# A change to a kernel

A Trainium2 kernel in raw Bass. Each change is traced through the code before it is run; then its result is given, and at the end why.

## The inputs

The reference program's inputs, by name, type and shape:

~~~text
L0_attn_x: float32 [2, 2048, 256]
L0_attn_ln1_w: float32 [256]
L0_attn_ln1_b: float32 [256]
L0_attn_q_w: float32 [64, 256]
L0_attn_q_b: float32 [64]
L0_attn_k_w: float32 [64, 256]
L0_attn_k_b: float32 [64]
L0_attn_v_w: float32 [256, 256]
L0_attn_v_b: float32 [256]
L0_attn_o_w: float32 [256, 256]
L0_attn_o_b: float32 [256]
L0_attn_ln2_w: float32 [256]
L0_attn_ln2_b: float32 [256]
L0_attn_f1_w: float32 [1024, 256]
L0_attn_f1_b: float32 [1024]
L0_attn_f2_w: float32 [256, 1024]
L0_attn_f2_b: float32 [256]
L0_ffn_gate_w: float32 [8, 256]
L0_ffn_w1: float32 [8, 1024, 256]
L0_ffn_b1: float32 [8, 1024]
L0_ffn_w2: float32 [8, 256, 1024]
L0_ffn_b2: float32 [8, 256]
L0_c: float32 [2, 256]
L0_wmod: float32 [256, 1536]
~~~

## The kernel

This version passes the check below. Parts that the changes do not touch are left out, as marked.

~~~python
from contextlib import ExitStack
import numpy as np
import concourse.bass as bass
from concourse import mybir
F32 = mybir.dt.float32
F32R = mybir.dt.float32r
BF16 = mybir.dt.bfloat16
I32 = mybir.dt.int32
U32 = mybir.dt.uint32
ALU = mybir.AluOpType
ACT = mybir.ActivationFunctionType
AX_X = mybir.AxisListType.X
P = 128
LN_EPS = 1e-5
ATTN_EPS = 1e-6
DVE_ROUND = 52
# ... lines 17 to 24 stand in the diff
    MH = H // P
    E = w1.shape[0]
    T = B * N
    TT = 2
    NT = B * TT
    GB = TT * P
    GW = NT * P
    NG = N // GB
    NF = wqk.shape[-1] // 2
# ... lines 34 to 43 left out
    with ExitStack() as ctx:
        def sb(name, shape, dt=F32):
            return ctx.enter_context(nc.sbuf_tensor(name, shape, dt))
# ... lines 47 to 57 left out
        wqk_hi, wqk_lo = (sb(f"wqk_{s}", [P, KD, 2 * NF], F32R) for s in ("hi", "lo"))
        wvo_hi, wvo_lo = (sb(f"wvo_{s}", [P, KD, D], F32R) for s in ("hi", "lo"))
        up_hi_both = sb("up_hi", [P, 2, KD, H], F32R)
# ... lines 61 to 63 left out
        up_hi, up_lo, down_hi, down_lo = ([both[:, s_] for s_ in (0, 1)]
                                          for both in (up_hi_both, up_lo_both, down_hi_both, down_lo_both))
        FFN = 1
        raw_up = sb("raw_up", [P, KD, H])
        raw_down = sb("raw_down", [P, MH, D])
        gate_sb = sb("gate_sb", [P, KD, E])
        mod = sb("mod", [P, B, 6, D])
        SA, CA, GA, SB_, CB, GATE_B = range(6)
        b2_all = mod[:, :, 0:4, :]
        ob_bc = sb("ob_bc", [P, D])
# ... lines 74 to 81 stand in the diff
        b1_cur = sb("b1_cur", [P, MH])
        b2_cur = sb("b2_cur", [P, D])
        ones = sb("ones", [P, P])
# ... lines 85 to 91 left out
        xa = sb("xa", [P, NT, D])
# ... lines 93 to 100 left out
        elu = sb_marked("elu", [P, GW])
# ... lines 102 to 110 left out
        h2 = sb("h2", [P, NT, D])
# ... lines 112 to 159 left out
        wmod_raw = sb_over("wmod_raw", [P, KD, 6 * D], "act_lo")
        first_up = sb_over("first_up", [P, KD, H], "up_lo")
# ... lines 162 to 166 left out
        v_raw = x2[:, 0:2, :]
        o_raw = x2[:, 2:4, :]
        wqk_raw = res[:, 0, :].rearrange("p (k n) -> p k n", k=KD)
        wvo_raw = hob[:, 0:2, :]
        rep = sb_over("rep", [P, 8, P], "xt2_hi")
        cvec = sb("cvec", [P, KD, B])
        csig = sb("csig", [P, KD, B])
        TP = [bank("tp0"), bank("tp1")]
# ... lines 175 to 181 stand in the diff
        ATTENDED = ((0, 0, AT[0]), (1, 0, AT[2]), (0, 1, AT[1]), (1, 1, TP[0]))
        up_bank = {TWO: [FF[0], FF[1], AT[0], AT[1]], THREE: [FF[0], FF[1], AT[0]]}
        y_bank = [YP, AT[2], AT[1]]
        s = {}
        def S(name):
# ... lines 187 to 194 stand in the diff
                t1_lo t2_lo h_ready hob_ready xn1_ready elu_min qk_ready
                v_ready act_split gap_ready picked_ready pos_ready weights_ready masked h2_ready state_ready xn2_ready middle_ready
# ... lines 197 to 206 left out
        NORM_A, NORM_1, NORM_2, NORM_B = range(4)
# ... lines 208 to 214 left out
        def group_of(src, b, g):
            return src.rearrange("b (g t p) d -> b g p t d", t=TT, p=P)[b, g]
# ... lines 217 to 239 left out
        @block.sync
        def _(sp):
# ... lines 242 to 259 stand in the diff
            sp.dma_start(b1_all[:], b1).then_inc(s["ld_ffn"], 16)
            sp.dma_start(first_up[:], w1[0].rearrange("(k p) n -> p k n", p=P)).then_inc(s["ld_first"], 16)
            def load_x(n):
                sp.wait_ge(s["xn1_ready"], n * B)
                sp.wait_ge(s["hob_ready"], n)
                for b in range(B):
                    sp.dma_start(xa[:, TT * b:TT * b + TT, :], group_of(x, b, n)).then_inc(s["x_loaded"], 16)
            def load_residual(a):
                sp.wait_ge(s["x2_ready"], a * B)
                for b in range(B):
                    sp.dma_start(xr[:, TT * b:TT * b + TT, :], group_of(x, b, a)).then_inc(s["xr_loaded"], 16)
            def load_last_residual():
                sp.wait_ge(s["xn1_ready"], NG * B)
                sp.wait_ge(s["hob_ready"], NG)
                for b in range(B):
                    sp.dma_start(xa[:, TT * b:TT * b + TT, :], group_of(x, b, NG - 1)).then_inc(s["xr_last"], 16)
            def store_x2(f):
                sp.wait_ge(s["x2_ready"], f * B + B)
                for b in range(B):
                    sp.dma_start(group_of(out, b, f), x2[:, TT * b:TT * b + TT, :]).then_inc(s["x2_stored"], 16)
            load_x(1)
            sp.wait_ge(s["wprep"], 4)
# ... lines 282 to 347 left out
        def _(pe):
            def product(dst, lhs, rhs, chunks):
# ... lines 350 to 354 left out
                    pe.matmul(dst, lh, rl, start=False, stop=False)
                    last = pe.matmul(dst, ll, rh, start=False, stop=(k == chunks - 1))
# ... lines 357 to 394 stand in the diff
                                         vec[:, LN2B.start + k:LN2B.start + k + 1], start=(k == 0), stop=(k == KD - 1))
                last.then_inc(s["ffn_bias_mm"], 1)
            def transpose_group(src, banks, done, tiles=WHOLE):
                for k in range(KD):
                    for t in range(tiles.start, tiles.stop):
                        last = pe.transpose(banks[k][:, P * t:P * t + P], src[:, t, P * k:P * k + P], ident[:])
                    last.then_inc(s[done], 1)
# ... lines 402 to 408 stand in the diff
                transpose_group(xn1, TP, "t1_done")
# ... lines 410 to 448 left out
            def ffn_up(f, chunks, first=False):
                for m in chunks:
                    if m < 2:
                        if not first:
                            pe.wait_ge(s["ff2_read"], f * NT - NT + m + 1)
                    else:
                        pe.wait_ge(s["gelu_done"], f * MH + m - 1)
                    hid = slice(P * m, P * m + P)
                    product(FF[m % 2][:], lambda k: (up_hi[FFN][:, k, hid], up_lo[FFN][:, k, hid]),
                            lambda k: (xt2_hi[:, k, :], xt2_lo[:, k, :]), KD).then_inc(s["ff1_done"], 1)
            def ffn_down(f, tiles):
                for t in tiles:
# ... lines 461 to 463 left out
                    for m in range(MH):
                        if t == 0:
                            pe.wait_ge(s["act_split"], f * MH + m + 1)
                        first, last = m == 0, m == MH - 1
# ... lines 468 to 510 left out
            def rows_back(u):
                pe.wait_ge(s["rows_loaded"], u * 16 + TWO * 16)
                pe.wait_ge(s["rt_lo_done"], u)
                for k in range(KD):
                    for t in range(TWO):
                        last = pe.transpose(TP[0][:, P * (TWO * k + t):P * (TWO * k + t) + P],
                                            rows[:, t, P * k:P * k + P], ident[:])
                last.then_inc(s["rt_done"], TWO)
            def iteration(i, A, F, G, NEXT, first=False):
# ... lines 520 to 528 stand in the diff
                    queries_keys(i)
                    values(i)
                if F:
# ... lines 532 to 557 left out
                if G:
# ... lines 559 to 573 stand in the diff
                    pe.wait_ge(s["t3_copied"], LAST * KD)
                    rows_back(AHEAD_U[0])
                if F:
# ... lines 577 to 589 stand in the diff
            iteration(NG - 1, True, True, True, False)
# ... lines 591 to 679 left out
        def _(act):
            steps = [0]
            def step(ins):
                steps[0] += 1
                ins.then_inc(s["act_step"], 1)
# ... lines 685 to 690 stand in the diff
                act.wait_ge(s[SHIFTED[kind]], n + 1)
                for t in range(NT):
                    last = act.activation(dst[:, t, 0:D], src[:, t, 0:D], ACT.Identity, bias=shift[kind][:, t:t + 1],
                                          scale=rstd[kind][:, t:t + 1])
# ... lines 695 to 697 left out
            def norm_h(n, u_read=0):
                act.wait_ge(s["t1_done"], n * KD)
                if u_read:
                    act.wait_ge(s["h3_ready"], u_read[0])
                normed(NORM_1, n, xa, xn1)
# ... lines 703 to 722 stand in the diff
                    act.activation(hi[:, k, :], banks[k][:], ACT.Copy).then_inc(s[sem_out], 1)
# ... lines 724 to 733 left out
            def iteration(i, A, F, G, NEXT, first=False):
                if A:
                    act.wait_ge(s["qk_done"], i + 1)
# ... lines 737 to 744 stand in the diff
                if F:
                    gelu(i - 1, range(2, 3))
                if A:
                    act.wait_ge(s["kt_done"], i + 1)
# ... lines 749 to 754 stand in the diff
                    head(h3t, TP, "t3_done", "t3_copied", (i - 2) * KD)
                if F:
                    gelu(i - 1, range(5, 8))
# ... lines 758 to 786 stand in the diff
            iteration(NG - 1, True, True, True, False)
# ... lines 788 to 792 left out
            def relus_ahead(u):
                act.wait_ge(s["l2_done"], u)
                banks = up_bank[THREE]
                for m in range(MH):
                    src = banks[m % len(banks)][:, 0:P * TWO]
# ... lines 798 to 803 left out
            def expert_tile(u, width):
                if width == THREE:
                    act.wait_ge(s["rt_done"], u + THREE)
                    act.activation(rt_hi[:, :, TWO * P:THREE * P], TP[1][:, 0:KD * P].rearrange("p (k n) -> p k n", k=KD),
                                   ACT.Copy).then_inc(s["rt_hi_done"], 1)
                act.wait_ge(s["l2_done"], u)
                banks = up_bank[width]
                for m in range(MH):
                    src = banks[m % len(banks)][:, 0:P * width]
# ... lines 813 to 836 left out
            with experts(act) as e:
                pairs, odd, units = expert(act, e)
                act.wait_ge(s["up_loaded"], e * 16 + 16)
                act.activation(other(up_hi_both, e), raw_up[:], ACT.Copy).then_inc(s["up_hi_ready"], 1)
# ... lines 841 to 847 left out
        def _(dve):
            steps = [0]
            base = [0]
            def step(ins, n=1):
                steps[0] += n
                ins.then_inc(s["dve_step"], n)
            def settle():
                dve.wait_ge(s["dve_step"], base[0] + steps[0])
# ... lines 856 to 862 stand in the diff
            step(V.memset(neg_half[:], -0.5))
# ... lines 864 to 868 left out
            dve.wait_ge(s["silu_e"], 1)
            step(V.tensor_scalar(csig[:], csig[:], 1.0, None, ALU.add))
            settle()
            step(V.reciprocal(csig[:], csig[:]))
# ... lines 873 to 888 stand in the diff
                settle()
# ... lines 890 to 901 left out
            def scale(kind, dst, src, shift_row, tiles):
                for t in range(tiles.start, tiles.stop):
                    last = V.scalar_tensor_tensor(dst[:, t, 0:D], src[:, t, 0:D], rstd[kind][:, t:t + 1],
                                                  mod[:, t // TT, shift_row, :], ALU.mult, ALU.add)
                last.then_inc(s[APPLIED[kind]], 1)
            def stats_x(n):
                dve.wait_ge(s["x_loaded"], n * 32 + 32)
                dve.wait_ge(s["rstd_a_ready"], n)
                moments(NORM_A, xa, WHOLE)
            def centre_x(n):
                dve.wait_ge(s["ve_a_ready"], n * NT + NT)
                centre(NORM_A, xa, xa, CA, WHOLE)
            def h_of(n):
                dve.wait_ge(s["rstd_a_ready"], n + 1)
                settle()
                scale(NORM_A, xa, xa, SA, WHOLE)
            def stats_h(n):
                dve.wait_ge(s["h_ready"], n + 1)
                norm_stats(NORM_1, n, xa)
# ... lines 921 to 936 left out
            def modulate(rows_, one_plus, shift_row, done):
# ... lines 938 to 941 left out
                for b in range(B):
                    part = rows_[:, TT * b:TT * b + TT, 0:D]
                    last = V.tensor_tensor(part, part, mod[:, b, shift_row:shift_row + 1, :].broadcast_to([P, TT, D]),
# ... lines 945 to 958 stand in the diff
                settle()
                step(V.tensor_scalar(scratch, scratch, 1.0, None, ALU.subtract))
                settle()
                step(V.tensor_tensor(g, g, scratch, ALU.mult))
# ... lines 963 to 1017 stand in the diff
                    V.tensor_tensor(lo[:, k, :], banks[k][:], hi[:, k, :].bitcast(F32), ALU.subtract) \
# ... lines 1019 to 1027 left out
            def values_out(a):
                dve.wait_ge(s["kv_done"], a * TT)
                for b in range(B):
                    dve.wait_ge(s["v_done"], a * B + b + 1)
                    V.tensor_tensor(val[:, TT * b:TT * b + TT, 0:D], AT[1 + b][:].rearrange("p (t n) -> p t n", t=TT),
                                    bvo_bc[:, None, :].broadcast_to([P, TT, D]), ALU.add).then_inc(s["v_ready"], 1)
            def split_act(f, chunks):
                for m in chunks:
                    dve.wait_ge(s["gelu_done"], f * MH + m + 1)
                    V.tensor_tensor(act_lo[:, m, :], gelu_ring[:, m % RING, :], act_hi[:, m, :].bitcast(F32),
                                    ALU.subtract).then_inc(s["act_split"], 1)
# ... lines 1039 to 1094 left out
            def attended(a):
# ... lines 1096 to 1104 left out
                for b, t, bk in ATTENDED:
                    row = TT * b + t
                    last = V.scalar_tensor_tensor(h2[:, row, :], bk[:, 0:D], rden[:, row:row + 1], hob[:, row, :],
                                                  ALU.mult, ALU.add)
                last.then_inc(s["h2_ready"], 1)
            def middle_state(a):
                dve.wait_ge(s["kv_done"], a * TT + 1)
                dve.wait_ge(s["state_ready"], a)
                V.tensor_tensor(middle[:], state[:], carry_bank, ALU.add).then_inc(s["middle_ready"], 1)
            def carry_state(a):
                dve.wait_ge(s["kv_done"], a * TT + TT)
                dve.wait_ge(s["middle_ready"], a + 1)
                V.tensor_tensor(state[:], middle[:], carry_bank, ALU.add).then_inc(s["state_ready"], 1)
            def tile_out(f, t):
                dve.wait_ge(s["ff2_done"], f * NT + t + 1)
                V.tensor_tensor(x2[:, t, :], down_bank[t][:, 0:D], res[:, t, :], ALU.add).then_inc(s["ff2_read"], 1)
# ... lines 1121 to 1125 left out
            def add_residual(f, b, x_rows):
                dve.wait_ge(s["ff2_read"], f * NT + TT * b + TT)
# ... lines 1128 to 1135 left out
                V.tensor_tensor(x2[:, part, :], x2[:, part, :], x_rows[:, part, :], ALU.add).then_inc(s["x2_ready"], 1)
            def iteration(i, A, F, G, NEXT, first=False):
                if G:
# ... lines 1139 to 1149 stand in the diff
                    elu_max(i)
                    values_out(i)
                if G:
# ... lines 1153 to 1161 stand in the diff
                    mask(i)
# ... lines 1163 to 1170 stand in the diff
                    dve.wait_ge(s["first_hi"], 1)
# ... lines 1172 to 1190 stand in the diff
                if F and A:
                    split_act(i - 1, range(5, 6))
# ... lines 1193 to 1202 left out
                if A:
                    stats_2(i)
# ... lines 1205 to 1211 stand in the diff
                    dve.wait_ge(s["first_hi"], 2)
# ... lines 1213 to 1220 stand in the diff
                    rest(xt2_hi, xt2_lo, [AT[1], AT[2]], "t2_hi", "t2_lo", i)
                if F and A:
                    add_residual(i - 1, 0, xr if NEXT else xr_late)
# ... lines 1224 to 1233 left out
            def rows_rest(u):
                dve.wait_ge(s["rt_hi_done"], u + TWO)
                V.tensor_tensor(rt_lo[:, :, 0:TWO * P], TP[0][:].rearrange("p (k n) -> p k n", k=KD),
                                rt_hi[:, :, 0:TWO * P].bitcast(F32), ALU.subtract).then_inc(s["rt_lo_done"], TWO)
# ... lines 1238 to 1240 left out
            def third_rest(u):
                dve.wait_ge(s["rt_hi_done"], u + THREE)
                V.tensor_tensor(rt_lo[:, :, TWO * P:THREE * P], TP[1][:, 0:KD * P].rearrange("p (k n) -> p k n", k=KD),
                                rt_hi[:, :, TWO * P:THREE * P].bitcast(F32), ALU.subtract).then_inc(s["rt_lo_done"], 1)
            def splits(u, width, chunks):
                for m in chunks:
                    dve.wait_ge(s["relu_done"], u * MH + width * (m + 1))
                    V.tensor_tensor(r_lo[:, m, 0:P * width], r_ring[:, m, 0:P * width],
                                    r_hi[:, m, 0:P * width].bitcast(F32), ALU.subtract).then_inc(s["r_split"], width)
# ... lines 1250 to 1402 left out
        def _(pool):
# ... lines 1404 to 1406 left out
            def step(ins):
                steps[0] += 1
                ins.then_inc(s["pool_step"], 1)
            def settle():
                pool.wait_ge(s["pool_step"], base[0] + steps[0])
# ... lines 1412 to 1441 left out
            def power(kind, n):
                pool.wait_ge(s[NORMED[kind]], n * B)
                pool.wait_ge(s[VE[kind]], n * NT + NT)
                alone(pool)
                step(G_.tensor_scalar(shift[kind][:], mv[kind][:, :, 0], -1.0, None, ALU.mult))
                step(root(kind))
                settle()
                G_.tensor_tensor(shift[kind][:], shift[kind][:], rstd[kind][:], ALU.mult).then_inc(s[SHIFTED[kind]], 1)
# ... lines 1450 to 1472 left out
            def load_up(e):
                G_.dma_start(raw_up[:], w1[e].rearrange("(k p) n -> p k n", p=P)).then_inc(s["up_loaded"], 16)
            def load_down(e):
                G_.dma_start(raw_down[:], w2[e].rearrange("(m p) n -> p m n", p=P)).then_inc(s["down_loaded"], 16)
            def iteration(i, A, F, G, NEXT, first=False):
# ... lines 1478 to 1480 left out
                if F:
# ... lines 1482 to 1494 stand in the diff
            pool.wait_ge(s["dve_step"], 8)
# ... lines 1496 to 1507 stand in the diff
                G_.indirect_dma_start(out.rearrange("b n d -> (b n) d"),
                                      bass.IndirectOffsetOnAxis(ap=skip_u[:, 0:1], axis=0),
                                      pad_rows[:, t, 0:D], None, bounds_check=T - 1, oob_is_err=False,
                                      compute_op=ALU.add).then_inc(s["summed"], 16)
# ... lines 1512 to 1519 left out
            def sum_rows(u, width):
                for t in range(width):
                    pool.wait_ge(s["y_ready"], u + t + 1)
                    alone(pool)
                    G_.indirect_dma_start(out.rearrange("b n d -> (b n) d"),
                                          bass.IndirectOffsetOnAxis(ap=tok_u[:, t:t + 1], axis=0),
                                          y[:, t, :], None, bounds_check=T - 1, oob_is_err=False,
                                          compute_op=ALU.add).then_inc(s["summed"], 16)
# ... lines 1528 to 1561 left out
def kernel(**inputs):
    import concourse.bacc as bacc
    from concourse.bass_utils import run_bass_kernel_spmd
    def given(name):
        return np.asarray(inputs["L0_" + name])
    def columns(v, n=P):
        return v.reshape(-1, n).T
    layout = {
        "x": given("attn_x"),
# ... lines 1571 to 1587 stand in the diff
        "w1": given("ffn_w1").transpose(0, 2, 1),
        "b1": given("ffn_b1").reshape(8, 8, P).transpose(2, 0, 1),
        "w2": given("ffn_w2").transpose(0, 2, 1),
# ... lines 1591 to 1602 left out
~~~

## The check

Each version is built for the chip and then run in the instruction-level simulator with its race detector on. The run must end, and the outputs must be finite and agree with the reference within bounds. A version can fail by a data race, a semaphore race, a deadlock, NaN or inf, wrong values, a read of memory that it has not written, or a refusal by the build. The simulator fills memory that was never written with NaN and refuses most reads of bytes that still belong to an earlier tile. The race detector takes semaphore waits and drains, with what follows from them, as order. Queue order serves between TensorE's matmuls and transposes, except in the row-tile case below; on another engine it does not order a compute instruction's write after an earlier compute instruction's read, whatever the distance. It also counts as data races, when nothing orders them, two engines on one PSUM bank and 32-partition quadrant, reads included; two matmuls from different row tiles of one tiling mode into one bank and quadrant; and two Pool instructions in which different Q7 cores both read or both write the same 16 partitions, the cores being counted from each operand's start partition. A wait on an engine's compute instruction covers its earlier compute instructions. Most reads of SBUF or PSUM bytes last written under another tensor's name are refused, padding included.

## Change 1, to the kernel above

~~~diff
--- before.py
+++ after.py
@@ -17,8 +17,8 @@
 POOL_ROUND = 8
 DOWN_HEADS = 4
 EARLY = 2
-def adaln_moe_program(nc, x, c, wmod, wqk, qk_b, ln1_w, ln1_b, v_w, v_b, o_w, o_b, ln2_w, ln2_b,
-                      f1, f1_b, f2, f2_b, gate, w1, b1, w2, b2, out):
+AWAKE = 10
+def adaln_moe_program(nc, x, c, wmod, wqk, vecs, v_w, o_w, o_b, f1, f2, f2_b, gate, w1, b1, w2, b2, out):
     B, N, D = x.shape
     KD = D // P
     H = f1.shape[-1]
@@ -74,8 +74,9 @@
         f2b_bc = sb("f2b_bc", [P, D])
         bvo_bc = sb("bvo_bc", [P, D])
         gb_bc = sb("gb_bc", [P, 2, D])
-        vec = sb("vec", [P, 16])
         LN1W, LN1B, LN2W, LN2B, VB = (slice(KD * n, KD * n + KD) for n in range(5))
+        QKB, F1_B = slice(5 * KD, 5 * KD + 1), slice(5 * KD + 1, 5 * KD + 1 + MH)
+        vec = sb("vec", [P, F1_B.stop])
         qkb = sb("qkb", [P, 3])
         f1b = sb("f1b", [P, MH])
         b1_all = sb("b1_all", [P, E, MH])
@@ -175,7 +176,7 @@
         AT = [bank("at0"), bank("at1"), bank("at2")]
         FF = [bank("ff0"), bank("ff1")]
         YP = bank("yp")
-        mod_bank = [TP[0], TP[1], FF[0], FF[1], FF[0], FF[1]]
+        mod_bank = [TP, FF, AT]
         F1B = slice(D + 8, D + 8 + MH)
         down_bank = [FF[0], FF[1], AT[0], YP]
         carry_bank = TP[1][:, 0:DV]
@@ -187,8 +188,8 @@
             if name not in s:
                 s[name] = sem(name)
             return s[name]
-        for name in """ld_c ld_mod ld_mod_rest ld_vec ld_attn ld_ffn ld_first ld_rows consts mod_w mod_c silu_e silu_rep mod_mm mod_copied mod_ready
-                prep_vec wvo_mm wvo_raw_ready wprep ffn_bias ffn_bias_mm bias_ready first_hi pool_step dve_step
+        for name in """ld_c ld_mod ld_mod_rest ld_vec ld_qk ld_vo ld_ob ld_up ld_ffn ld_first consts ones_set silu_e silu_rep mod_mm mod_copied mod_ready
+                prep_vec qkb_mm wvo_mm wvo_raw_ready whead wprep ffn_head ffn_bias_mm bias_ready ffn_down_ready first_hi pool_step dve_step
                 x_loaded xr_loaded x2_stored scattered b2_first
                 t1_done t2_done t3_done qk_done v_done kt_done s_done av_done kv_done ff1_done ff2_done
                 gate_done rank_done t1_hi t2_hi t3_copied elu_exp gate_exp gelu_done kt_copied
@@ -242,18 +243,13 @@
             wmod_in = wmod.rearrange("(k p) n -> p k n", p=P)
             sp.dma_start(cvec[:], c).then_inc(s["ld_c"], 16)
             sp.dma_start(wmod_raw[:, :, 0:2 * D], wmod_in[:, :, 0:2 * D]).then_inc(s["ld_mod"], 16)
-            for b in range(B):
-                sp.dma_start(xa[:, TT * b:TT * b + TT, :], group_of(x, b, 0)).then_inc(s["x_loaded"], 16)
-            for k, v in ((LN1W, ln1_w), (LN1B, ln1_b), (LN2W, ln2_w), (LN2B, ln2_b), (VB, v_b)):
-                sp.dma_start(vec[:, k], v).then_inc(s["ld_vec"], 16)
-            sp.dma_start(wqk_raw, wqk.rearrange("(k p) n -> p k n", p=P)).then_inc(s["ld_attn"], 16)
-            sp.dma_start(v_raw, v_w.rearrange("(k p) n -> p k n", p=P)).then_inc(s["ld_attn"], 16)
-            sp.dma_start(o_raw, o_w.rearrange("(k p) n -> p k n", p=P)).then_inc(s["ld_attn"], 16)
-            sp.dma_start(qkb[:, 0:1], qk_b).then_inc(s["ld_attn"], 16)
-            sp.dma_start(ob_bc[:], o_b.partition_broadcast(P)).then_inc(s["ld_attn"], 16)
+            sp.dma_start(vec[:], vecs).then_inc(s["ld_vec"], 16)
+            sp.dma_start(wqk_raw, wqk.rearrange("(k p) n -> p k n", p=P)).then_inc(s["ld_qk"], 16)
+            sp.dma_start(v_raw, v_w.rearrange("(k p) n -> p k n", p=P)).then_inc(s["ld_vo"], 16)
+            sp.dma_start(o_raw, o_w.rearrange("(k p) n -> p k n", p=P)).then_inc(s["ld_vo"], 16)
             sp.dma_start(wmod_raw[:, :, 2 * D:6 * D], wmod_in[:, :, 2 * D:6 * D]).then_inc(s["ld_mod_rest"], 16)
-            sp.dma_start(raw_up[:], f1.rearrange("(k p) n -> p k n", p=P)).then_inc(s["ld_ffn"], 16)
-            sp.dma_start(f1b[:], f1_b).then_inc(s["ld_ffn"], 16)
+            sp.dma_start(raw_up[:], f1.rearrange("(k p) n -> p k n", p=P)).then_inc(s["ld_up"], 16)
+            sp.dma_start(ob_bc[:], o_b.partition_broadcast(P)).then_inc(s["ld_ob"], 16)
             sp.dma_start(raw_down[:], f2.rearrange("(m p) n -> p m n", p=P)).then_inc(s["ld_ffn"], 16)
             sp.dma_start(f2b_bc[:], f2_b.partition_broadcast(P)).then_inc(s["ld_ffn"], 16)
             sp.dma_start(gate_sb[:], gate.rearrange("(k p) n -> p k n", p=P)).then_inc(s["ld_ffn"], 16)
@@ -357,38 +353,45 @@
                 return last
             for name, per_tile in (("rt_done", TWO), ("l1_done", TWO * MH), ("l2_done", TWO)):
                 pe.sem_inc(s[name], per_tile)
+            def mod_products(n):
+                for b in range(B):
+                    for k in range(KD):
+                        last = pe.matmul(mod_bank[n][b][:], rep[:, B * k + b, :],
+                                         wmod_raw[:, k, 512 * n:512 * n + 512], start=(k == 0), stop=(k == KD - 1))
+                    last.then_inc(s["mod_mm"], 1)
+            def keep_clock(products, bank_):
+                for _ in range(products):
+                    pe.matmul(bank_[:, 0:P], ones[:], ones[:], start=True, stop=True)
+            pe.wait_ge(s["ones_set"], 1)
+            keep_clock(AWAKE, AT[2])
             pe.wait_ge(s["ld_mod"], 16)
             pe.wait_ge(s["silu_rep"], KD * B)
-            def mod_products(n, b):
-                for k in range(KD):
-                    last = pe.matmul(mod_bank[2 * n + b][:], rep[:, B * k + b, :], wmod_raw[:, k, 512 * n:512 * n + 512],
-                                     start=(k == 0), stop=(k == KD - 1))
-                last.then_inc(s["mod_mm"], 1)
-            for b in range(B):
-                mod_products(0, b)
-            pe.wait_ge(s["ld_attn"], 16 * 5)
+            mod_products(0)
+            pe.wait_ge(s["ld_vo"], 16 * 2)
             for k in range(KD):
                 for n in range(KD):
                     last = pe.matmul(FF[1][:, D * k:D * k + D], v_raw[:, n, P * k:P * k + P], o_raw[:, n, :],
                                      start=(n == 0), stop=(n == KD - 1))
             last.then_inc(s["wvo_mm"], 1)
-            pe.wait_ge(s["ld_vec"], 16 * 5)
+            pe.wait_ge(s["ld_vec"], 16)
+            pe.wait_ge(s["ld_qk"], 16)
             for k in range(KD):
                 last = pe.matmul(YP[:, D:D + 1], wqk_raw[:, k, :], vec[:, LN1B.start + k:LN1B.start + k + 1],
                                  start=(k == 0), stop=(k == KD - 1))
-            pe.wait_ge(s["wvo_raw_ready"], 1)
+            last.then_inc(s["qkb_mm"], 1)
             pe.wait_ge(s["prep_vec"], 2 * KD)
             for k in range(KD):
-                pe.matmul(YP[:, 0:D], rep[:, 4 + k, :], wvo_raw[:, k, :], start=(k == 0), stop=False)
+                pe.matmul(YP[:, 0:D], rep[:, 6 + k, :], o_raw[:, k, :], start=(k == 0), stop=False)
+            pe.wait_ge(s["wvo_raw_ready"], 1)
             for k in range(KD):
-                last = pe.matmul(YP[:, 0:D], rep[:, 6 + k, :], o_raw[:, k, :], start=False, stop=(k == KD - 1))
+                last = pe.matmul(YP[:, 0:D], rep[:, 4 + k, :], wvo_raw[:, k, :], start=False, stop=(k == KD - 1))
             last.then_inc(s["wvo_mm"], 1)
             pe.wait_ge(s["ld_mod_rest"], 16)
-            mod_products(1, 0)
-            pe.wait_ge(s["wprep"], 4)
-            mod_products(1, 1)
+            pe.wait_ge(s["whead"], 2 * KD)
+            mod_products(1)
+            mod_products(2)
             def ffn_bias():
-                pe.wait_ge(s["ld_ffn"], 16 * 6)
+                pe.wait_ge(s["ld_up"], 16)
                 for m in range(MH):
                     for k in range(KD):
                         last = pe.matmul(YP[:, F1B.start + m:F1B.start + m + 1], raw_up[:, k, P * m:P * m + P],
@@ -402,7 +405,7 @@
             def t1(a, first=False):
                 pe.wait_ge(s["xn1_ready"], a * B + B)
                 if first:
-                    pe.wait_ge(s["mod_ready"], 2)
+                    pe.wait_ge(s["mod_ready"], 2 * B)
                 else:
                     pe.wait_ge(s["h2_ready"], a)
                     pe.wait_ge(s["state_ready"], a)
@@ -520,9 +523,7 @@
                 if F:
                     pe.wait_ge(s["t2_hi"], (i - 1) * KD + KD)
                     pe.wait_ge(s["t2_lo"], (i - 1) * KD + KD)
-                    if not G:
-                        pe.wait_ge(s["mod_copied"], 4)
-                    ffn_up(i - 1, range(0, 1), first=not G)
+                    ffn_up(i - 1, range(0 if G else 1, 1))
                 if A:
                     if G:
                         pe.wait_ge(s["ff2_read"], (i - 2) * NT + 3)
@@ -559,15 +560,15 @@
                     ranks(i - 2)
                 if A:
                     carry(i, 1)
+                if F and not G:
+                    pe.wait_ge(s["ffn_down_ready"], 4)
                 if F:
                     ffn_down(i - 1, (0, 1) if A else (1,))
                     if A:
                         pe.wait_ge(s["h2_ready"], i + 1)
                     ffn_down(i - 1, (2,))
                 if first:
-                    pe.wait_ge(s["mod_copied"], 2)
-                    mod_products(2, 0)
-                    mod_products(2, 1)
+                    keep_clock(AWAKE - 2, FF[0])
                 if A:
                     t2(i)
                 if not A:
@@ -577,13 +578,19 @@
                     if G:
                         pe.wait_ge(s["pos_ready"], i - 1)
                     ffn_down(i - 1, (3,))
+                if first:
+                    pe.wait_ge(s["t2_hi"], KD)
+                    pe.wait_ge(s["t2_lo"], KD)
+                    pe.wait_ge(s["bias_ready"], 3)
+                    ffn_up(0, range(0, 1), first=True)
                 if NEXT:
                     t1(i + 1)
             pe.wait_ge(s["consts"], 1)
             t1(0, first=True)
+            pe.wait_ge(s["mod_copied"], 4)
             pe.wait_ge(s["wprep"], 7)
             iteration(0, True, False, False, True, first=True)
-            pe.wait_ge(s["bias_ready"], 8)
+            pe.wait_ge(s["bias_ready"], 4)
             iteration(1, True, True, False, True)
             with pe.Fori(2, NG - 1) as i:
                 iteration(i, True, True, True, True)
@@ -685,6 +692,8 @@
                 act.wait_ge(s["act_step"], steps[0])
             for name, per_tile in (("rt_hi_done", TWO), ("relu_done", TWO * MH)):
                 act.sem_inc(s[name], per_tile)
+            for b in range(B):
+                act.dma_start(xa[:, TT * b:TT * b + TT, :], group_of(x, b, 0)).then_inc(s["x_loaded"], 16)
             act.wait_ge(s["ld_c"], 16)
             act.activation(csig[:], cvec[:], ACT.Exp, scale=-1.0).then_inc(s["silu_e"], 1)
             def normed(kind, n, src, dst):
@@ -703,20 +712,40 @@
             def norm_2(a):
                 act.wait_ge(s["t2_done"], a * KD)
                 normed(NORM_2, a, h2, xn2)
-            act.wait_ge(s["ld_vec"], 16 * 5)
-            act.wait_ge(s["ld_ffn"], 16 * 6)
-            for k in range(KD):
-                act.activation(up_hi[FFN][:, k, :], raw_up[:, k, :], ACT.Identity,
-                               scale=vec[:, LN2W.start + k:LN2W.start + k + 1]).then_inc(s["ffn_bias"], 1)
             def mod_copies(n):
                 for b in range(B):
                     act.wait_ge(s["mod_mm"], 2 * n + b + 1)
-                    act.activation(mod[:, b, 2 * n:2 * n + 2, :].rearrange("p j d -> p (j d)"), mod_bank[2 * n + b][:],
+                    act.activation(mod[:, b, 2 * n:2 * n + 2, :].rearrange("p j d -> p (j d)"), mod_bank[n][b][:],
                                    ACT.Copy).then_inc(s["mod_copied"], 1)
+            def attention_scales():
+                act.wait_ge(s["ones_set"], 1)
+                for b in range(B):
+                    act.wait_ge(s["mod_mm"], b + 1)
+                    act.activation(mod[:, b, SA, :], mod_bank[0][b][:, 0:D], ACT.Copy).then_inc(s["mod_ready"], 1)
+                    act.activation(mod[:, b, CA, :], mod_bank[0][b][:, D:2 * D], ACT.Identity, bias=ones[:, 0:1]) \
+                        .then_inc(s["mod_ready"], 1)
+            def attention_heads():
+                act.wait_ge(s["ld_vec"], 16)
+                act.wait_ge(s["ld_qk"], 16)
+                for k in range(KD):
+                    act.activation(wqk_hi[:, k, :], wqk_raw[:, k, :], ACT.Identity,
+                                   scale=vec[:, LN1W.start + k:LN1W.start + k + 1]).then_inc(s["whead"], 1)
+                act.wait_ge(s["wvo_mm"], 1)
+                act.activation(wvo_raw, FF[1][:].rearrange("p (k n) -> p k n", k=KD), ACT.Copy) \
+                    .then_inc(s["wvo_raw_ready"], 1)
+                for k in range(KD):
+                    act.activation(wvo_hi[:, k, :], FF[1][:, D * k:D * k + D], ACT.Identity,
+                                   scale=vec[:, LN1W.start + k:LN1W.start + k + 1]).then_inc(s["whead"], 1)
+            def up_heads():
+                act.wait_ge(s["ld_up"], 16)
+                for k in range(KD):
+                    act.activation(up_hi[FFN][:, k, :], raw_up[:, k, :], ACT.Identity,
+                                   scale=vec[:, LN2W.start + k:LN2W.start + k + 1]).then_inc(s["ffn_head"], 1)
             def down_heads():
+                act.wait_ge(s["ld_ffn"], 16 * 4)
                 for n in range(2):
                     act.activation(down_hi[FFN][:, 4 * n:4 * n + 4, :], raw_down[:, 4 * n:4 * n + 4, :], ACT.Copy) \
-                        .then_inc(s["ffn_bias"], 1)
+                        .then_inc(s["ffn_head"], 1)
             def head(hi, banks, done, sem_out, base):
                 for k in range(KD):
                     act.wait_ge(s[done], base + k + 1)
@@ -737,8 +766,8 @@
                     act.activation(elu[:], AT[0][:], ACT.Relu, bias=qkb[:, 2:3], scale=-1.0).then_inc(s["elu_min"], 1)
                     act.wait_ge(s["elu_min"], i + 1)
                     act.activation(elu[:], elu[:], ACT.Exp, scale=-1.0).then_inc(s["elu_exp"], 1)
-                if first:
-                    down_heads()
+                if F and not G:
+                    act.wait_ge(s["ffn_down_ready"], 4)
                 if F:
                     act.wait_ge(s["ff2_done"], (i - 1) * NT)
                     gelu(i - 1, range(0, 2))
@@ -749,6 +778,10 @@
                     act.wait_ge(s["kv_done"], i * TT)
                     act.activation(kt[:, 0:TT, :], AT[0][:, 0:GB].rearrange("p (t n) -> p t n", t=TT), ACT.Copy) \
                         .then_inc(s["kt_copied"], 1)
+                if first:
+                    down_heads()
+                    act.wait_ge(s["ld_first"], 16)
+                    act.activation(up_hi[0][:], first_up[:], ACT.Copy).then_inc(s["first_hi"], 1)
                 if F:
                     gelu(i - 1, range(3, 5))
                 if G:
@@ -758,29 +791,25 @@
                 if G:
                     act.wait_ge(s["gap_ready"], i - 1)
                     act.activation(e2[:], gap[:], ACT.Exp).then_inc(s["gate_exp"], 1)
-                if first:
-                    act.wait_ge(s["ld_first"], 16)
-                    act.activation(up_hi[0][:], first_up[:], ACT.Copy).then_inc(s["first_hi"], 1)
-                    norm_h(1)
                 if A and not NEXT:
                     act.wait_ge(s["ld_first"], 32)
                     act.activation(down_hi[0][:], first_down[:], ACT.Copy).then_inc(s["first_hi"], 1)
                 if A:
                     norm_2(i)
-                if first:
-                    mod_copies(2)
-                if A:
                     act.wait_ge(s["ff1_done"], i * MH)
                     head(xt2_hi, [AT[1], AT[2]], "t2_done", "t2_hi", i * KD)
                 if NEXT:
-                    if not first:
-                        norm_h(i + 1, G and [i - 1])
+                    norm_h(i + 1, G and [i - 1])
                     attention_rows(i + 1)
+            attention_scales()
+            attention_heads()
+            mod_copies(1)
             norm_h(0)
-            mod_copies(1)
+            mod_copies(2)
             attention_rows(0)
+            up_heads()
             iteration(0, True, False, False, True, first=True)
-            act.wait_ge(s["bias_ready"], 8)
+            act.wait_ge(s["bias_ready"], 4)
             iteration(1, True, True, False, True)
             with act.Fori(2, NG - 1) as i:
                 iteration(i, True, True, True, True)
@@ -856,7 +885,7 @@
             V = nc.vector
             for name, per_tile in (("meta_read", TWO), ("r_split", TWO * MH), ("rt_lo_done", TWO), ("y_ready", TWO)):
                 dve.sem_inc(s[name], per_tile)
-            V.memset(ones[:], 1.0).then_inc(s["mod_c"], 1)
+            V.memset(ones[:], 1.0).then_inc(s["ones_set"], 1)
             step(V.memset(state[:], 0.0))
             step(V.memset(q1[:], 0.0))
             step(V.memset(val[:, :, D:DV], 1.0))
@@ -873,16 +902,11 @@
             settle()
             step(V.tensor_tensor(csig[:], csig[:], cvec[:], ALU.mult))
             settle()
-            dve.wait_ge(s["mod_c"], 1)
+            dve.wait_ge(s["ones_set"], 1)
             for k in range(KD):
                 for b in range(B):
                     V.tensor_scalar(rep[:, B * k + b, :], ones[:], csig[:, k, b:b + 1], None, ALU.mult) \
                         .then_inc(s["silu_rep"], 1)
-            dve.wait_ge(s["ld_vec"], 16 * 5)
-            for n, src in enumerate((LN1B, VB)):
-                for k in range(KD):
-                    V.tensor_scalar(rep[:, 4 + 2 * n + k, :], ones[:], vec[:, src.start + k:src.start + k + 1], None,
-                                    ALU.mult).then_inc(s["prep_vec"], 1)
             def moments(kind, src, tiles):
                 for t in range(tiles.start, tiles.stop):
                     step(V.bn_stats(stats[:, t, :], src[:, t, 0:D]))
@@ -945,14 +969,15 @@
                                            ALU.add)
                 last.then_inc(s[done], 1)
             stats_x(0)
+            dve.wait_ge(s["ld_vec"], 16)
+            for n, src in enumerate((LN1B, VB)):
+                for k in range(KD):
+                    V.tensor_scalar(rep[:, 4 + KD * n + k, :], ones[:], vec[:, src.start + k:src.start + k + 1], None,
+                                    ALU.mult).then_inc(s["prep_vec"], 1)
             dve.wait_ge(s["rstd_a_ready"], 1)
             for t in range(NT):
                 step(V.tensor_scalar(xa[:, t, :], xa[:, t, :], mv[NORM_A][:, t, 0:1], rstd[NORM_A][:, t:t + 1],
                                      ALU.subtract, ALU.mult))
-            for b in range(B):
-                dve.wait_ge(s["mod_mm"], b + 1)
-                step(V.tensor_copy(mod[:, b, SA, :], mod_bank[b][:, 0:D]))
-                V.tensor_scalar(mod[:, b, CA, :], mod_bank[b][:, D:2 * D], 1.0, None, ALU.add).then_inc(s["mod_ready"], 1)
             def floor_gate(row, scratch, done):
                 g = mod[:, :, row, :]
                 step(V.tensor_scalar(scratch, g, 0.0, 2.0, ALU.is_ge, ALU.mult))
@@ -963,55 +988,47 @@
                 settle()
                 V.scalar_tensor_tensor(g, g, 0.25, scratch, ALU.max, ALU.mult).then_inc(s[done], 1)
             settle()
-            dve.wait_ge(s["mod_ready"], 2)
+            dve.wait_ge(s["mod_ready"], 2 * B)
             modulate(xa, CA, SA, "h_ready")
-            dve.wait_ge(s["ld_attn"], 16 * 5)
-            dve.wait_ge(s["ld_vec"], 16 * 5)
+            stats_h(0)
             for k in range(KD):
-                step(V.tensor_scalar(elu[:, P * k:P * k + P], wqk_raw[:, k, :],
-                                     vec[:, LN1W.start + k:LN1W.start + k + 1], None, ALU.mult))
-            settle()
-            ewqk = elu[:, 0:KD * P].rearrange("p (k n) -> p k n", k=KD)
-            V.tensor_copy(wqk_hi[:], ewqk).then_inc(s["wprep"], 1)
-            dve.wait_ge(s["wprep"], 1)
-            V.tensor_tensor(wqk_lo[:], ewqk, wqk_hi[:].bitcast(F32), ALU.subtract).then_inc(s["wprep"], 1)
-            dve.wait_ge(s["wvo_mm"], 1)
-            V.tensor_copy(wvo_raw, FF[1][:].rearrange("p (k n) -> p k n", k=KD)).then_inc(s["wvo_raw_ready"], 1)
+                dve.wait_ge(s["whead"], k + 1)
+                V.scalar_tensor_tensor(wqk_lo[:, k, :], wqk_raw[:, k, :], vec[:, LN1W.start + k:LN1W.start + k + 1],
+                                       wqk_hi[:, k, :].bitcast(F32), ALU.mult, ALU.subtract).then_inc(s["wprep"], 1)
+            dve.wait_ge(s["wvo_raw_ready"], 1)
             for k in range(KD):
-                step(V.tensor_scalar(h2[:, k, :], FF[1][:, D * k:D * k + D],
-                                     vec[:, LN1W.start + k:LN1W.start + k + 1], None, ALU.mult))
-            settle()
-            V.tensor_copy(wvo_hi[:], h2[:, 0:2, :]).then_inc(s["wprep"], 1)
-            dve.wait_ge(s["wprep"], 3)
-            V.tensor_tensor(wvo_lo[:], h2[:, 0:2, :], wvo_hi[:].bitcast(F32), ALU.subtract).then_inc(s["wprep"], 1)
-            dve.wait_ge(s["wprep"], 4)
-            stats_h(0)
+                dve.wait_ge(s["whead"], KD + k + 1)
+                V.scalar_tensor_tensor(wvo_lo[:, k, :], wvo_raw[:, k, :],
+                                       vec[:, LN1W.start + k:LN1W.start + k + 1],
+                                       wvo_hi[:, k, :].bitcast(F32), ALU.mult, ALU.subtract).then_inc(s["wprep"], 1)
+            dve.wait_ge(s["qkb_mm"], 1)
             dve.wait_ge(s["wvo_mm"], 2)
             V.tensor_copy(bvo_bc[:], YP[:, 0:D]).then_inc(s["wprep"], 1)
-            step(V.tensor_tensor(qkb[:, 0:1], qkb[:, 0:1], YP[:, D:D + 1], ALU.add))
+            step(V.tensor_tensor(qkb[:, 0:1], vec[:, QKB], YP[:, D:D + 1], ALU.add))
             settle()
             step(V.tensor_scalar(qkb[:, 2:3], qkb[:, 0:1], -1.0, None, ALU.mult))
             V.tensor_scalar(qkb[:, 1:2], qkb[:, 0:1], 1.0, None, ALU.add).then_inc(s["wprep"], 1)
             settle()
             dve.sem_inc(s["wprep"], 1)
-            for k in range(KD):
-                dve.wait_ge(s["ffn_bias"], k + 1)
-                V.scalar_tensor_tensor(up_lo[FFN][:, k, :], raw_up[:, k, :], vec[:, LN2W.start + k:LN2W.start + k + 1],
-                                       up_hi[FFN][:, k, :].bitcast(F32), ALU.mult, ALU.subtract) \
-                    .then_inc(s["bias_ready"], 1)
             dve.wait_ge(s["consts"], 1)
             V.tensor_copy(next_slot[:], slot_base[:]).then_inc(s["bias_ready"], 1)
-            dve.wait_ge(s["bias_ready"], 3)
+            dve.wait_ge(s["bias_ready"], 1)
             step(V.tensor_scalar(next_slot[:, 0:1], next_slot[:, 0:1], float(OFF), None, ALU.subtract))
             settle()
             dve.wait_ge(s["wprep"], 7)
-            dve.wait_ge(s["bias_ready"], 3)
+            def up_rests():
+                for k in range(KD):
+                    dve.wait_ge(s["ffn_head"], k + 1)
+                    V.scalar_tensor_tensor(up_lo[FFN][:, k, :], raw_up[:, k, :],
+                                           vec[:, LN2W.start + k:LN2W.start + k + 1],
+                                           up_hi[FFN][:, k, :].bitcast(F32), ALU.mult, ALU.subtract) \
+                        .then_inc(s["bias_ready"], 1)
             def down_rests(pieces):
                 for n in pieces:
-                    dve.wait_ge(s["ffn_bias"], 3 + n // 2)
+                    dve.wait_ge(s["ffn_head"], 3 + n // 2)
                     V.tensor_tensor(down_lo[FFN][:, 2 * n:2 * n + 2, :], raw_down[:, 2 * n:2 * n + 2, :],
                                     down_hi[FFN][:, 2 * n:2 * n + 2, :].bitcast(F32), ALU.subtract) \
-                        .then_inc(s["bias_ready"], 1)
+                        .then_inc(s["ffn_down_ready"], 1)
             def rest(hi, lo, banks, hi_done, lo_done, n):
                 for k in range(KD):
                     dve.wait_ge(s[hi_done], n * KD + k + 1)
@@ -1139,11 +1156,12 @@
                     tile_out(i - 2, NT - 1)
                 if A:
                     rest(xt1_hi, xt1_lo, TP, "t1_hi", "t1_lo", i)
+                if F and A and not G:
+                    down_rests(range(4))
                 if G:
                     add_residual(i - 2, 1, xr if A else xr_late)
                 if first:
-                    stats_x(1)
-                    centre_x(1)
+                    up_rests()
                 if G:
                     stats_x2(i - 2)
                 if A:
@@ -1153,9 +1171,6 @@
                     centre_x2(i - 2, WHOLE)
                 if F:
                     split_act(i - 1, range(0, 2))
-                if first:
-                    dve.wait_ge(s["ffn_bias_mm"], 1)
-                    V.tensor_tensor(f1b[:], f1b[:], YP[:, F1B], ALU.add).then_inc(s["bias_ready"], 1)
                 if G:
                     h3_of(i - 2)
                 if A:
@@ -1163,8 +1178,10 @@
                 if F and A and not G:
                     dve.wait_ge(s["mod_copied"], 4)
                     step(V.tensor_scalar(mod[:, :, CB, :], mod[:, :, CB, :], 1.0, None, ALU.add))
+                    floor_gate(GA, gb_bc[:], "mod_ready")
+                    dve.wait_ge(s["mod_ready"], 2 * B + 1)
                     floor_gate(GATE_B, gb_bc[:], "mod_ready")
-                    dve.wait_ge(s["mod_ready"], 4)
+                    dve.wait_ge(s["mod_ready"], 2 * B + 2)
                     step(V.tensor_copy(gb_bc[:, 0, :], mod[:, 0, GATE_B, :]))
                     step(V.tensor_tensor(gb_bc[:, 1, :], mod[:, 1, GATE_B, :], mod[:, 0, GATE_B, :], ALU.subtract))
                 if A and not NEXT:
@@ -1172,19 +1189,16 @@
                     V.tensor_tensor(up_lo[0][:], first_up[:], up_hi[0][:].bitcast(F32), ALU.subtract) \
                         .then_inc(s["up_ready"], 1)
                 if first:
-                    dve.wait_ge(s["mod_copied"], 2)
-                    floor_gate(GA, gb_bc[:], "mod_ready")
-                    h_of(1)
-                    stats_h(1)
-                elif NEXT:
+                    middle_state(i)
+                if NEXT:
                     stats_x(i + 1)
                 if F:
                     split_act(i - 1, range(2, 5))
                 if NEXT and not first:
                     centre_x(i + 1)
-                if A:
+                if A and not first:
                     middle_state(i)
-                else:
+                if not A:
                     split_act(i - 1, range(5, 8))
                 if G:
                     best_two(i - 2)
@@ -1205,7 +1219,9 @@
                     carry_state(i)
                 if G:
                     gate_weights(i - 2)
-                if NEXT and not first:
+                if first:
+                    centre_x(i + 1)
+                if NEXT:
                     h_of(i + 1)
                     stats_h(i + 1)
                 if A and not NEXT:
@@ -1213,8 +1229,9 @@
                     V.tensor_tensor(down_lo[0][:], first_down[:], down_hi[0][:].bitcast(F32), ALU.subtract) \
                         .then_inc(s["down_ready"], 1)
                 if first:
-                    down_rests(range(4))
-                    dve.wait_ge(s["bias_ready"], 8)
+                    dve.wait_ge(s["ffn_bias_mm"], 1)
+                    V.tensor_tensor(f1b[:], vec[:, F1_B], YP[:, F1B], ALU.add).then_inc(s["bias_ready"], 1)
+                    dve.wait_ge(s["bias_ready"], 4)
                 if F and A:
                     ffn_tiles_out(i - 1)
                 if A:
@@ -1482,13 +1499,11 @@
                     residual(i - 1)
                 if NEXT:
                     scale_of(NORM_A, i + 1, (i + 1) * NT + NT)
-                if first:
-                    power(NORM_1, 1)
                 if A:
                     power(NORM_2, i)
                 if NEXT:
                     h_plus_ob(i + 1)
-                if NEXT and not first:
+                if NEXT:
                     power(NORM_1, i + 1)
                 if G and A:
                     scatter(i - 2)
@@ -1496,12 +1511,11 @@
             scale_of(NORM_A, 0, NT)
             power(NORM_1, 0)
             pool.wait_ge(s["wvo_mm"], 2)
-            pool.wait_ge(s["ld_attn"], 16 * 5)
+            pool.wait_ge(s["ld_ob"], 16)
+            pool.wait_ge(s["wprep"], 2 * KD)
             h_plus_ob(0)
-            pool.wait_ge(s["ld_ffn"], 16 * 6)
-            pool.wait_ge(s["wprep"], 7)
+            pool.wait_ge(s["ld_ffn"], 16 * 4)
             iteration(0, True, False, False, True, first=True)
-            pool.wait_ge(s["mod_ready"], 3)
             iteration(1, True, True, False, True)
             start = steps[0]
             for t in range(TWO):
@@ -1571,17 +1585,13 @@
         "c": given("c").reshape(2, 2, P).transpose(2, 1, 0),
         "wmod": given("wmod"),
         "wqk": np.concatenate([given("attn_q_w"), given("attn_k_w")], 0).T,
-        "qk_b": columns(np.concatenate([given("attn_q_b"), given("attn_k_b")], 0)),
-        "ln1_w": columns(given("attn_ln1_w")),
-        "ln1_b": columns(given("attn_ln1_b")),
+        "vecs": np.concatenate([columns(given("attn_" + n)) for n in ("ln1_w", "ln1_b", "ln2_w", "ln2_b", "v_b")]
+                               + [columns(np.concatenate([given("attn_q_b"), given("attn_k_b")], 0)),
+                                  columns(given("attn_f1_b"))], 1),
         "v_w": given("attn_v_w"),
-        "v_b": columns(given("attn_v_b")),
         "o_w": given("attn_o_w").T,
         "o_b": given("attn_o_b"),
-        "ln2_w": columns(given("attn_ln2_w")),
-        "ln2_b": columns(given("attn_ln2_b")),
         "f1": given("attn_f1_w").T,
-        "f1_b": columns(given("attn_f1_b")),
         "f2": given("attn_f2_w").T,
         "f2_b": given("attn_f2_b"),
         "gate": given("ffn_gate_w").T,
~~~

### Trace

1. Hunks in order.
 - Signature and `vec`: one `vecs` input, `QKB`, `F1_B`.
 - `mod_bank = [TP, FF, AT]`.
 - Semaphore names; SP loads split into `ld_qk`, `ld_vo`, `ld_up`, `ld_ob`, `ld_ffn`; the first x load moves to the ACT queue.
 - PE prologue: `keep_clock`, all six modulation products early, `qkb_mm`, `whead`.
 - PE iterations: `ffn_up(0, 0..1)` moves into iteration 0; `ffn_down_ready`.
 - ACT: weight heads and `mod` scales.
 - DVE: low parts, `up_rests`, `down_rests` and GA flooring in iteration 1, `f1b` late, `middle_state` early.
 - Pool: waits changed, `power(NORM_1, 1)` after `power(NORM_2, 0)`.
 - Host: columns concatenated.

2. `vecs` layout. With KD=2, MH=8, slices 0..10 are LN1W, LN1B, LN2W, LN2B, VB; QKB is column 10; F1_B is 11..19. The host order is ln1_w, ln1_b, ln2_w, ln2_b, v_b, then q/k bias (one column of 128), then f1_b (8). That is 19 columns, equal to `F1_B.stop`, and the signature order follows the layout dictionary as printed.

3. Does every load reach its count? `ld_vo` gets two DMAs (wait 32). `ld_ffn` gets raw_down, f2b_bc, gate_sb, b1_all: 64, matching `16 * 4`. `ld_vec`, `ld_qk`, `ld_up`, `ld_ob` get 16 each. `x_loaded` gets 32 from ACT; SP's `load_x(1)` waits `xn1_ready` at B first, so the wait at 32 cannot be met by its increments. A DMA posts a full 16 only when all its data landed, as the Trainium skill's DMA page states.

4. `mod_bank` hazards in the prologue. Products 0 go to TP[0], TP[1]; ACT reads them into SA and CA with four `mod_ready` increments, and `t1(0)` waits `2 * B` = 4 before writing TP. Products 1 go to FF; FF[1] held v·o, read only by ACT now (wvo_raw, wvo_hi), and PE waits `whead` at 4 first. Products 2 go to AT[0], AT[1]; `pe.wait_ge(s["mod_copied"], 4)` stands before iteration 0 uses AT. `keep_clock` on AT[2] meets only later PE writes in the prologue. The wait closes the bank question.

5. Is there a cycle in the prologue? PE needs `wvo_raw_ready` (ACT, after `wvo_mm` 1) and `prep_vec` 4 (DVE, after `stats_x(0)`). ACT's `mod_copies(1)` needs `mod_mm` 4, which needs `whead` 4, already issued. `norm_h(0)` needs Pool's NORM_1, from DVE `stats_h(0)`, from `mod_ready` 4. `mod_copies(2)` follows `norm_h(0)`, and PE issues products 2 before `t1`. No engine waits on a later one of its own.

6. Weight preparation. `rep` slots 4,5 hold LN1B, 6,7 VB; PE uses 6+k with `o_raw` and 4+k with `wvo_raw`, consistent. `wprep` counts 2 + 2 + 1 + 1 + 1 = 7, and PE waits 7. `wqk_lo` is `wqk_raw*ln - hi`, waiting `whead` k+1; `wvo_lo` waits KD+k+1 and `wvo_raw_ready`. The YP reads wait `qkb_mm` and `wvo_mm` 2; PE's next YP write comes after `wprep` 7.

7. Does Pool overwrite `wvo_raw` (in `hob`) too early with `h_plus_ob(0)`? It waits `wvo_mm` 2 for PE's reads and `wprep` `2 * KD` = 4 for DVE's; ACT's write is before both.

8. `bias_ready`: next_slot 1, `up_rests` 2 (total 3), f1b (4), all from DVE in order. PE's wait at 3 before `ffn_up(0, range(0, 1), first=True)` therefore covers both up_lo chunks and, through `ffn_head`, up_hi. `xt2` is covered by `t2_hi` and `t2_lo` at KD. In iteration 1 `range(0 if G else 1, 1)` is empty, so chunk 0 is not computed twice; iteration 2 has G and uses the full range. ACT's `ff1_done` wait at i=1 is 8, so xt2 is not overwritten early.

9. FF[0] in iteration 0: the kept clock products write it after `mod_copied` 4, and `ffn_up` restarts it with a start matmul. The replaced code wrote FF[0] at the same point. No other reader is printed before gelu.

10. Iteration 0 on ACT, Pool and DVE. Pool: `scale_of(NORM_A, 1)` needs `stats_x(1)`; `power(NORM_2, 0)` needs `stats_2(0)`; then `h_plus_ob(1)`; then `power(NORM_1, 1)` needs `stats_h(1)`. DVE: `middle_state(0)`, `stats_x(1)`, `stats_2(0)`, xt2 rest, `carry_state`, `centre_x(1)`, `h_of(1)`, `stats_h(1)`. ACT: `norm_2(0)`, xt2 head, `norm_h(1)`. The orders agree. `middle_state` needs `kv_done` 1, after kt_copied, which ACT gives before `down_heads`; no printed DVE work after it is needed by that carry.

11. `ffn_down_ready` in iteration 1: ACT waits 4 after its elu work and before gelu. DVE gives it after `rest(xt1…)`, which needs only the t1 heads. `ffn_head` totals 2 + 2 = 4, and `3 + n // 2` reaches 4. PE waits 4 before `ffn_down`. No cycle.

12. Removed waits. PE lost `ld_ffn`, yet reads gate_sb from i=2; ffn_down_ready ← ffn_head ← ACT's `ld_ffn` 64 orders it.

13. GA is now floored in iteration 1 and Pool's `mod_ready` 3 is gone. Does Pool read GA? `residual` is left out, but `tile_out` adds unscaled down products to `res`, so a gate belongs after it, in `add_residual` on DVE at the end of iteration 1. The flooring waits `mod_copied` 4, and `mod_ready` 5 and 6 order both uses of the gb_bc scratch. The printed lines show no earlier reader.

14. `f1b` is read from YP at the end of iteration 0, after `ffn_bias_mm`; PE and ACT wait `bias_ready` 4 before iteration 1. Whether a left-out PE product writes YP in between is not printed; the visible YP users, `ffn_down` tile 3 and the ranks, start later.

15. Forecast: no printed line yields a fault. The riskiest access is the early `ffn_up` of chunk 0, closed by `pe.wait_ge(s["bias_ready"], 3)` with `t2_lo`. The dropped Pool wait and the late YP read remain as smaller doubts. A pass is expected.

Verdict before the run: it passes the check (chance of passing: 73 in 100).

### Result

The version passed the check. It also gave the right result on a Trainium2 chip.

## Why change 1 passed

A near version failed with a data race:

~~~text
RaceCondition: Single-core race (core 0)
READ(raw_up) without proper synchronization with prior op WRITE(raw_up) that updates ld_up to 16, but this READ only waited on ld_up >= 0. The prior op is SDMA packets on HWDGE queue of SP (qSPDynamicHW) engines 0,1,2,3,4,5,6,7,8,9,10,11,12,13,14,15 (#7 on engine 0).
Prior Instruction I-67 :  SP DMACopy out=[dt.float32@raw_up_set:[[2048, 128], [1024, 2], [1, 1024]]] in=[dt.float32@in_f1_set:[[1024, 128], [131072, 2], [1, 1024]]] queue=qSPDynamicHW mode=Copy oob_is_err=True cce_op=AluOpType.bypass single_packet=False ant_dge_precooked=True  update:S[ld_up]+=16
[cut]
~~~

From that version to this one:

~~~diff
--- before.py
+++ after.py
@@ -392,4 +392,5 @@
             mod_products(2)
             def ffn_bias():
+                pe.wait_ge(s["ld_up"], 16)
                 for m in range(MH):
                     for k in range(KD):
~~~

The place where the near version breaks is the split of the load counters. `raw_up` is filled by SP's DMA, which now raises `ld_up`, and it has three early readers on other engines. ACT's `up_heads` waits `act.wait_ge(s["ld_up"], 16)`. DVE's `up_rests` waits `ffn_head`, which `up_heads` raises after that wait. PE's `ffn_bias` uses `raw_up[:, k, P * m:P * m + P]` as a matmul operand, and `pe.wait_ge(s["ld_up"], 16)` replaces its old wait for all six `ld_ffn` loads.

The near version lacks exactly that PE line. Its message names the write, I-67, SP's copy of `in_f1_set` into `raw_up_set`, updating `ld_up` to 16, and a read that "only waited on ld_up >= 0". The reading instruction is cut off, but of the three printed early readers only the `ffn_bias` matmul is left without the wait, and the one line added directly before it removes the race. ACT's wait orders ACT, and DVE through `ffn_head`, and PE inherits it only through a semaphore chain, which the run shows was missing.

The deciding rule comes from the message and from the Trainium skill's DMA page: a load's semaphore shows that its data has landed only at the full increment of 16, so a reader ordered by that semaphore must be ordered after that count. `ld_up` receives one DMA, so 16 is exact.

The trace in hindsight. The forecast was right, but no step tested the PE wait that the near version lacks. Step 3 counted `ld_up` as 16; step 12 said "PE lost `ld_ffn`" and followed only `gate_sb`, never the `raw_up` read in `ffn_bias`.

Step 10 is false: "xt2 rest, carry_state, centre_x(1), h_of(1), stats_h(1)". On DVE the code has `stats_2(0)`, `carry_state`, `centre_x(1)`, `h_of(1)`, `stats_h(1)`, the `f1b` addition, and only then the xt2 rest.

The other recounted numbers hold: 19 columns, `wprep` 7, `bias_ready` 4, `ffn_head` 4. Step 13's place for the GA gate was a guess; steps 10, 12 and 14 also leaned on left-out lines. The pass settles the doubts about the dropped Pool wait and the late YP read for the checker.

To carry over. When one load counter is split into several, list every engine that reads each loaded buffer and find that engine's own wait, or a semaphore chain, on the new counter's full value. A wait on another reader's engine is not enough by itself.
